# A change to a kernel

A Trainium2 kernel in raw Bass. Each change is traced through the code before it is run; then its result is given, and at the end why.

## The inputs

The reference program's inputs, by name, type and shape:

~~~text
x: float32 [32, 256, 128]
adj: float32 [32, 256, 256]
L0_gnn_epsilon: float32 []
L0_gnn_W1: float32 [128, 512]
L0_gnn_b1: float32 [512]
L0_gnn_rms_weight: float32 [512]
L0_gnn_W2: float32 [512, 128]
L0_gnn_b2: float32 [128]
L0_ffn_W_gat: float32 [128, 16]
L0_ffn_att_src: float32 [4, 4]
L0_ffn_att_dst: float32 [4, 4]
L0_ffn_b_gat: float32 [16]
L0_ffn_ln_gamma: float32 [16]
L0_ffn_ln_beta: float32 [16]
L0_ffn_W1: float32 [4, 128, 256]
L0_ffn_b1: float32 [4, 256]
L0_ffn_W2: float32 [4, 256, 128]
L0_ffn_b2: float32 [4, 128]
L0_ffn_edge_index: int32 [2, 524288]
~~~

## The kernel

This version passes the check below. Parts that the changes do not touch are left out, as marked.

~~~python
from contextlib import ExitStack
import concourse.bass as bass
from concourse import mybir
P = 128
GRAPHS, NODES, D = 32, 256, 128
H = 512
M = GRAPHS * NODES
TILES = M // P
EXPERTS, HEADS, F = 4, 4, 256
HK = HEADS * EXPERTS
EDGES = 524288
ECOLS = EDGES // P
ETILES = ECOLS + TILES
ROW = 2 * HEADS + HK
OWN = M // P
SEG, KEEP1, REAL1, GROUP2, KEEP2, SENT = 128, 56, 24, 4, 56, 320
CELL = 16
BKEYS = P * CELL
SEG_B, KEEP_B1, GROUP_B2, KEEP_B2, OWNED = 128, 40, 4, 104, 384
CHUNKS = OWNED // P
BATCH = 16
K_REAL, K_FAR = 2048, 1 << 23
SEND = 10
PART = 80
FARCOLS = (ECOLS // SEG) * KEEP1
FB = 14
GATHER = 16
ACC = HEADS + HK
LN_EPS, RMS_EPS = 1e-5, 1e-6
LOW = -1e30
HC = H // P
FC = EXPERTS * F // P
GROUP, PAIR = 2 * P, 2
ARENA = 8 * OWNED * 2 + OWNED * ROW + 12 * OWNED
GROUPS = M // GROUP
KEPT = GROUPS // 4
EO = EXPERTS * D
BLOCK, SLOTS = 3, 4
BLOCKS = (GROUPS - KEPT) // BLOCK
def build(nc, x, adj, eps, W1, b1, rms_w, W2, b2, W_gat, att_src, att_dst, b_gat, ln_g, ln_b,
          We1, be1, We2, be2, edges, out):
    fp32, i32, bf16 = mybir.dt.float32, mybir.dt.int32, mybir.dt.bfloat16
    ALU, ACT, AX = mybir.AluOpType, mybir.ActivationFunctionType, mybir.AxisListType
    ctx = ExitStack()
    with ctx:
        def sb(name, shape, dt=fp32):
            return ctx.enter_context(nc.sbuf_tensor("sb_" + name, shape, dt))
        def pb(name, shape, dt=fp32):
            return ctx.enter_context(nc.psum_tensor("ps_" + name, shape, dt))
        def sem(name):
            return ctx.enter_context(nc.semaphore(name))
        table = nc.dram_tensor("table", [M + 1, ROW], fp32, kind="Internal").ap()
        state = nc.dram_tensor("state", [M + 1, ROW], fp32, kind="Internal").ap()
# ... lines 54 to 75 left out
        outputs = nc.dram_tensor("outputs", [(GROUPS - KEPT) * P, PAIR * EO], fp32, kind="Internal").ap()
        bkeys = nc.dram_tensor("bkeys", [P * BKEYS, 1], i32, kind="Internal").ap()
        arena = sb("arena", [P, ARENA])
        def region(at):
            def take(shape, dt=fp32):
                n = 1
                for k in shape:
                    n *= k
                words = n if dt in (fp32, i32) else (n + 1) // 2
                t = arena[:, take.at:take.at + words]
                take.at += words
                assert take.at <= ARENA, take.at
                t = t if dt == fp32 else t.bitcast(dt)
                letters = "abcd"[:len(shape)]
                if len(shape) > 1:
                    t = t.rearrange(f"p ({' '.join(letters)}) -> p {' '.join(letters)}",
                                    **{c: k for c, k in zip(letters[1:], shape[1:])})
                return t
            take.at = at
            return take
        src = x2nT[:, 0:ECOLS].bitcast(i32)
        dst = x2nT[:, ECOLS:2 * ECOLS].bitcast(i32)
        take = region(0)
        sent = take([SENT])
        where = take([SENT], i32)
        adjs = take([2, 2, NODES])
        shared = take.at
        work = take([3, ECOLS // 4])
        real1 = take([ECOLS // SEG, REAL1])
        lev2 = take([ECOLS // SEG // GROUP2, KEEP2])
        rank_w = take([5, SENT])
        keys_at = 8 * OWNED * 2 + OWNED + OWNED * ROW - ECOLS
        assert take.at <= keys_at
        keys = region(keys_at)([ECOLS // SEG, SEG])
        take = region(shared)
# ... lines 111 to 117 left out
        take = region(keys_at + ECOLS)
# ... lines 119 to 122 left out
        take = region(0)
        terms = take([8, OWNED])
        ow = take([2, HEADS, OWNED])
        assert 2 * CHUNKS * 16 * OWN <= take.at
        own = take([OWNED])
        rows = take([OWNED, ROW])
        assert take.at == keys_at + ECOLS
        idxT = take([OWNED], i32)
        dloT = take([OWNED], bf16)
        take.at += OWNED // 2
        parts_at = take.at
        bi = take([OWNED], i32)
        bw = take([8, OWNED])
        backT = ow.rearrange("p a h n -> p (a h) n")
        def parts_in(at):
            return region(at)([CHUNKS, BATCH, 3, ROW], bf16)
        part_words = CHUNKS * BATCH * 3 * ROW // 2
        parts = [parts_in(parts_at), parts_in(parts_at + part_words), parts_in(8 * OWNED)]
        hot_over_terms = region(0)([CHUNKS, OWN, BATCH], bf16)
        take = region(0)
# ... lines 143 to 145 left out
        take = region(0)
        srcs = take([ETILES], i32)
        dsts = take([ETILES], i32)
        take = region(0)
# ... lines 150 to 162 left out
        valid_n = sb("valid_n", [P, 4])
# ... lines 164 to 191 left out
        late = sb("late", [P, 2 * TILES * (ROW + HK)])
        agg = late[:, 0:TILES * ROW].rearrange("p (t c) -> p t c", c=ROW)
        odd = late[0:OWN, TILES * ROW:2 * TILES * ROW].rearrange("p (t c) -> p t c", c=ROW)
        gf = late[:, 2 * TILES * ROW:TILES * (2 * ROW + HK)].rearrange("p (t c) -> p t c", c=HK)
        gw = late[:, TILES * (2 * ROW + HK):].rearrange("p (t c) -> p t c", c=HK)
        lev1 = late[:, 0:FARCOLS].rearrange("p (g n) -> p g n", n=KEEP1)
        far_i = late[:, FARCOLS:2 * FARCOLS].bitcast(i32)
        half_block = P * FB // 2
        hot_lo = [late[:, k * half_block:(k + 1) * half_block].bitcast(bf16).rearrange("p (n c) -> p n c", c=FB) for k in range(2)]
        hot_hi = [late[:, (4 + k) * half_block // 2:(5 + k) * half_block // 2].bitcast(bf16).rearrange("p (n c) -> p n c", c=FB)
                  for k in range(2)]
        hot = [late[:, 2 * TILES * ROW:2 * TILES * ROW + CHUNKS * OWN * BATCH // 2].bitcast(bf16)
               .rearrange("p (c n b) -> p c n b", c=CHUNKS, b=BATCH), hot_over_terms]
# ... lines 205 to 223 left out
        ps_B = bank_O[:, 2 * D:2 * D + 2 * ROW]
        ps_F = bank_O[:, 0:TILES]
        ps_R, ps_X = bank_S[:, 0:NODES], bank_S[:, NODES:2 * NODES]
        halfH = [ps_H[:, k, 2 * j:2 * j + 2, :].rearrange("p a b -> p (a b)") for k in range(2) for j in range(2)]
        sums = [ps_H[:, :, :, :].rearrange("p a b n -> p (a b n)").rearrange("p (g w) -> p g w", g=4), ps_four[:, :, :]]
        banks = [bank_T[:, :], bank_A[:, :]] + halfH + [bank_O[:, :], bank_S[:, :]]
        names = ["src_loaded", "prep", "sorted_", "far_ready", "sent_ready", "bzero", "iotas", "hot_built", "hot_used",
                 "far_added", "merge_in", "merge_exp", "bk_loaded", "own_prep", "own_ready", "idx_in_psum", "idx_done", "far_taken", "dlo_done", "last_loaded",
                 "terms_in_psum", "terms_ready", "own_math", "exp_in", "exp_done", "back_ready", "back_in_psum", "backT_ready",
                 "vals_made", "hots_built", "hi_ready", "rem_ready", "mid_ready", "lo_ready", "agg_in_psum", "agg_out", "odd_moved", "agg_fin", "diff_ready", "total_in_psum",
                 "redo_ready", "staged_k", "staged_i", "rows_moved", "bk_clear", "xn_ready", "adjT_in_psum", "adjT_ready", "aggT_in_psum", "aggT_ready",
                 "h_in_psum", "sq_ready", "ss_in_psum", "u_ready", "s_ready", "o_in_psum", "x1_ready",
                 "x2n_ready", "x2nT_in_psum", "x2nT_ready", "tb_in_psum", "tb_ready", "weights", "ld_gat",
                 "const_a", "const_b", "gat_w", "wcat_ready", "state_init", "pool_const",
                 "edges_loaded", "edges_ready", "zero2_done",  "idx_ready", "dstf_ready", "eq_ready", "as_in_psum",
# ... lines 239 to 246 left out
        gathered = [sem(f"gathered{p}") for p in range(2)]
        tb_stored = [sem(f"tb_stored{p}") for p in range(2)]
        src_in, dst_in, state_in, row_stored = ([sem(f"{n}{p}") for p in range(2)]
                                                for n in ("src_in", "dst_in", "state_in", "row_stored"))
        out_stored = [sem(f"out_stored{p}") for p in range(2)]
        eo_stored = [sem(f"eo_stored{p}") for p in range(2)]
        eo_loaded = [sem(f"eo_loaded{k}") for k in range(SLOTS)]
        x_t = x.rearrange("g (u q) d -> g q u d", q=P)
        adj_t = adj.rearrange("g (u q) m -> g q u m", q=P)
        out_t = out.rearrange("g (u q) d -> g q u d", q=P)
        out_g = outputs.rearrange("(g p) c -> g p c", p=P)
        out_b = outputs.rearrange("(b g p) c -> b p g c", g=BLOCK, p=P)
        tab_t = table[0:M, :].rearrange("(g u q) c -> g q u c", u=2, q=P)
        FIRST, LOOP_FROM, LOOP_TO, END = -2, 6, GRAPHS - 2, GRAPHS + 5
        def piped(eng, step):
            for i in range(FIRST, LOOP_FROM):
                step(i, i % 2)
            with eng.Fori(LOOP_FROM // 2, LOOP_TO // 2) as j:
                step(2 * j, 0)
                step(2 * j + 1, 1)
            for i in range(LOOP_TO, END):
                step(i, i % 2)
        def on(i, lag):
            return not isinstance(i, int) or 0 <= i - lag < GRAPHS
        def some(eng, semaphore, value, most=GRAPHS):
            if not isinstance(value, int):
                eng.wait_ge(semaphore, value)
            elif value > 0:
                eng.wait_ge(semaphore, value if most is None else min(value, most))
        def alone(eng):
            eng.wait_ge(s["pool_const"], 2)
        def half(i, p):
            return (i - p) // 2 if isinstance(i, int) else (i - p) >> 1
        def batch_rows(k):
            return rows.rearrange("p (c n) v -> p c n v", c=CHUNKS)[:, :, k * BATCH:(k + 1) * BATCH, :]
        COMBINE_LINKS = 1 + (EXPERTS - 1) * BLOCK * PAIR
        def combine(eng, chain, done, n, gate, first, many, outputs_of):
            eng.tensor_copy(gate[:, 0:many, :], gates[:, bass.ds(first, many), :]).then_inc(s[chain], 1)
            eng.wait_ge(s[chain], n + 1)
            for e in range(EXPERTS):
                for u in range(many):
                    row = xs[:, bass.ds(first + u, 1), :].squeeze(1)
                    if e:
                        eng.wait_ge(s[chain], n + 2 + (e - 1) * many + u)
                    last = eng.scalar_tensor_tensor(row, outputs_of(u)[:, e * D:(e + 1) * D], gate[:, u, e:e + 1], row, ALU.mult, ALU.add)
                    if e < EXPERTS - 1:
                        last.then_inc(s[chain], 1)
            last.then_inc(s[done], 1)
        block = ctx.enter_context(nc.Block())
        @block.sync
        def _(sp):
            sp.dma_start(src, edges[0, :].rearrange("(p c) -> p c", p=P)).then_inc(s["src_loaded"], 16)
            sp.dma_start(dst, edges[1, :].rearrange("(p c) -> p c", p=P)).then_inc(s["src_loaded"], 16)
            n = 0
            for to, of in (
                (w1[:, :], W1), (b1_c[:, :], b1.rearrange("(c p) -> p c", p=P)),
                (rms_c[:, :], rms_w.rearrange("(c p) -> p c", p=P)),
                (w2[:, :, :], W2.rearrange("(c p) d -> p c d", p=P)),
                (b2_r[:, :], b2[None, :]),
# ... lines 306 to 322 left out
            for k in range(8):
                sp.dma_start(bkeys.rearrange("(p c) one -> p (c one)", p=P)[:, k * 256:(k + 1) * 256], bzeros[:, :]).then_inc(s["bzero"], 16)
            def step(i, p):
                q = 1 - p
                if on(i, -2):
                    some(sp, x_loaded[p], 16 * half(i + 2, p), None)
                    sp.dma_start(xs[:, bass.ds(2 * (i + 2), 2), :], x_t[bass.ds(i + 2, 1), :, :, :][0]).then_inc(x_loaded[p], 16)
                if on(i, -1):
                    some(sp, s["adjT_in_psum"], i)
                    sp.dma_start(adjs[:, q, :, :], adj_t[bass.ds(i + 1, 1), :, :, :][0]).then_inc(adj_loaded[q], 16)
                if on(i, 5):
                    sp.wait_ge(s["tb_ready"], i - 4)
                    sp.dma_start(tab_t[bass.ds(i - 5, 1), :, :, :][0], tb[:, q, :, :]).then_inc(tb_stored[q], 16)
# ... lines 336 to 341 left out
            with nc.allow_non_contiguous_dma(reason="four columns of the table"):
                sp.dma_start(a_dst[:, :, :], table[0:M, HEADS:2 * HEADS].rearrange("(t q) c -> q t c", q=P)).then_inc(s["last_loaded"], 16)
            sp.dma_start(last_node[:, :], table[M - 1:M, :].to_broadcast([P, ROW])).then_inc(s["last_loaded"], 16)
            def ostore(g, p):
                sp.wait_ge(s["eo_used"], PAIR * g + PAIR)
                sp.dma_start(out_g[bass.ds(g, 1), :, :][0], eo[:, p, :, :].rearrange("p k c -> p (k c)")).then_inc(eo_stored[p], 16)
# ... lines 348 to 354 left out
            with sp.If(again > 0):
                sp.wait_ge(s["zero2_done"], 1)
                sp.dma_start(srcs[:, 0:ECOLS], edges[0, :].rearrange("(p c) -> p c", p=P)).then_inc(s["edges_loaded"], 16)
                sp.dma_start(dsts[:, 0:ECOLS], edges[1, :].rearrange("(p c) -> p c", p=P)).then_inc(s["edges_loaded"], 16)
                sp.dma_start(table[M:M + 1, :], zrow[0:1, :]).then_inc(s["state_init"], 16)
                sp.dma_start(state[M:M + 1, :], st0[0:1, :]).then_inc(s["state_init"], 16)
# ... lines 361 to 366 left out
            def rstore(g, n, signal):
                sp.dma_start(out_t[bass.ds(g, n), :, :, :].rearrange("g q u d -> q g u d"),
                             xs[:, bass.ds(PAIR * g, PAIR * n), :].rearrange("q (g u) d -> q g u d", g=n)).then_inc(signal, 16)
# ... lines 370 to 384 left out
        def _(pool):
# ... lines 386 to 395 left out
            pool.memset(bzeros[:, :], 0).then_inc(s["bk_clear"], 1)
            pool.iota(iota_lo[:, :, :], pattern=[[1, P], [0, FB]], base=0, channel_multiplier=0, allow_small_or_imprecise_dtypes=True).then_inc(s["iotas"], 1)
            pool.iota(iota_own[:, :], pattern=[[1, OWN]], base=0, channel_multiplier=0, allow_small_or_imprecise_dtypes=True).then_inc(s["iotas"], 1)
            pool.iota(place0[:, :], pattern=[[0, 1]], base=0, channel_multiplier=CELL, allow_small_or_imprecise_dtypes=True).then_inc(s["iotas"], 1)
            pool.iota(self_keys[:, :], pattern=[[1 << 13, OWN]], base=(K_REAL << 13) + M - 1, channel_multiplier=OWN << 13).then_inc(s["iotas"], 1)
            last_place = pool.to_reg(P * BKEYS - 1)
            pool.wait_ge(s["bzero"], 8 * 16)
            def send(j, p, n):
                pool.wait_ge(s["sent_ready"], (n >> 2) + 1)
                if not isinstance(n, int):
                    pool.wait_ge(scattered[p], 16 * SEND * n)
                pool.tensor_copy(stage_k[:, p, :], sent.bitcast(i32)[:, bass.ds(j * SEND, SEND)]).then_inc(s["staged_k"], 1)
                pool.tensor_copy(stage_w[:, p, :], where[:, bass.ds(j * SEND, SEND)]).then_inc(s["staged_k"], 1)
                both = pool.to_reg(2 * j + 2)
                alone(pool)
                pool.wait_ge(s["staged_k"], both)
                for c in range(SEND):
                    pool.indirect_dma_start(bkeys, bass.IndirectOffsetOnAxis(ap=stage_w[:, p, c:c + 1], axis=0), stage_k[:, p, c:c + 1], None,
                                            bounds_check=last_place, oob_is_err=False).then_inc(scattered[p], 16)
# ... lines 415 to 422 left out
            def fetch(j, p, n):
                pool.wait_ge(s["idx_done"], (n >> 2) + 1)
                pool.tensor_copy(stage_i[:, p, :], idxT[:, bass.ds(j * GATHER, GATHER)]).then_inc(s["staged_i"], 1)
                one = pool.to_reg(j + 1)
                alone(pool)
                pool.wait_ge(s["staged_i"], one)
                for c in range(GATHER):
                    pool.indirect_dma_start(stage_r[:, p, c, :], None, table[0:M, :], bass.IndirectOffsetOnAxis(ap=stage_i[:, p, c:c + 1], axis=0),
                                            bounds_check=last_source, oob_is_err=False).then_inc(gathered[p], 16)
            def move(j, p, n):
                pool.wait_ge(gathered[p], 16 * GATHER * (n + 1))
                pool.tensor_copy(rows[:, bass.ds(j * GATHER, GATHER), :], stage_r[:, p, :, :]).then_inc(s["rows_moved"], 1)
                pool.wait_ge(s["rows_moved"], j + 1)
            fetch(0, 0, 0)
            fetch(1, 1, 0)
            BEFORE_KEYS = (OWNED * ROW - ECOLS) // (ROW * GATHER) // 2
# ... lines 439 to 457 left out
                def gather(rows, source, column, signal):
                    pool.indirect_dma_start(rows[:, :], None, source, bass.IndirectOffsetOnAxis(ap=idx[:, column:column + 1], axis=0),
                                            bounds_check=last_row, oob_is_err=False).then_inc(signal, 16)
                def edge_tile(t, p):
                    done, indices = pool.to_reg(t + 1), pool.to_reg(2 * t + 2)
                    alone(pool)
                    pool.wait_ge(s["idx_ready"], indices)
                    gather(srow, table, 0, src_in[p])
                    gather(drow, table, 1, dst_in[p])
                    gather(strow, state, 1, state_in[p])
                    alone(pool)
                    pool.wait_ge(s["newrow_ready"], done)
                    pool.indirect_dma_start(state, bass.IndirectOffsetOnAxis(ap=sidx[:, 0:1], axis=0), newrow[:, :], None,
                                            bounds_check=last_row, oob_is_err=False).then_inc(row_stored[p], 16)
# ... lines 472 to 485 left out
        def _(pe):
# ... lines 487 to 563 left out
            def experts(g, p, outs):
                def counts(b):
                    pe.wait_ge(s["hot_built"], 4 * g + b + 1)
                    for c in range(FB):
                        last = nc.tensor.matmul(ps_F, hot_lo[b % 2][:, :, c], hot_hi[b % 2][:, :, c],
                                                start=(isinstance(g, int) and g + b + c == 0),
                                                stop=(isinstance(g, int) and g == GROUPS - 1 and b == 3 and c == FB - 1))
                    last.then_inc(s["hot_used"], 1)
                more = not isinstance(g, int) or g < GROUPS
                for k in range(PAIR):
# ... lines 574 to 604 left out
            pe.wait_ge(s["redo_ready"], 1)
            pe.wait_ge(s["rows_moved"], OWNED // GATHER)
            pe.wait_ge(s["idx_done"], CHUNKS)
            for n in range(2 * HEADS):
                for c in range(CHUNKS):
                    last = nc.tensor.transpose(banks[n % 8][:, c * P:(c + 1) * P], rows[:, c * P:(c + 1) * P, n], ident[:, :])
                last.then_inc(s["terms_in_psum"], 1)
            for k in range(2 * HEADS):
                pe.wait_ge(s["back_ready"], 1)
                pe.wait_ge(s["exp_done"], 1)
                wt = terms[:, (k + HEADS) % (2 * HEADS), :]
                for c in range(CHUNKS):
                    last = nc.tensor.transpose(banks[k][:, c * P:(c + 1) * P], wt[:, c * P:(c + 1) * P], ident[:, :])
                last.then_inc(s["back_in_psum"], 1)
            for k in range(P // BATCH):
                pe.wait_ge(s["hots_built"], k + 1)
# ... lines 621 to 632 left out
                def edge_tile(t, p, j):
                    pe.wait_ge(s["dstf_ready"], t + 1)
                    pe.wait_ge(src_in[p], 16 * j + 16)
                    nc.tensor.matmul(bank_T[:, 0:P], dstf[:, 0:1].to_broadcast([P, P]), ident[:, :], start=True, stop=True)
                    for h in range(HEADS):
                        last = nc.tensor.matmul(halfH[0][:, h * P:(h + 1) * P], srow[:, h:h + 1].to_broadcast([P, P]),
                                                ident[:, :], start=True, stop=True)
                    last.then_inc(s["as_in_psum"], 1)
                    pe.wait_ge(s["vals_ready"], t + 1)
                    nc.tensor.matmul(bank_S[:, 0:ACC], eq[:, :], vals[:, :], start=True, stop=True).then_inc(s["sum_in_psum"], 1)
                with pe.Fori(0, ETILES // 2) as j:
                    edge_tile(2 * j, 0, j)
                    edge_tile(2 * j + 1, 1, j)
        @block.scalar
        def _(act):
            act.wait_ge(s["weights"], 16 * 16)
            act.wait_ge(s["pool_const"], 2)
            def step(i, p):
                q = 1 - p
                if on(i, 1):
                    act.wait_ge(s["h_in_psum"], i)
                    some(act, s["ss_in_psum"], i - 2)
                    for c in range(HC):
                        last = nc.scalar.activation(sq[:, q, c, :], ps_H[:, q, c, :], ACT.Square, bias=b1_c[:, c:c + 1])
                    last.then_inc(s["sq_ready"], 1)
                if on(i, 0):
                    act.wait_ge(s["aggT_in_psum"], i + 1)
                    some(act, s["h_in_psum"], i - 1)
                    nc.scalar.activation(aggT[:, p, :], ps_A, ACT.Identity).then_inc(s["aggT_ready"], 1)
                if on(i, 2):
                    act.wait_ge(s["rb_in_psum"], i - 1)
                    some(act, s["x2nT_in_psum"], i - 3)
                    some(act, s["u_ready"], i - 2)
                    nc.scalar.activation(rb[:, :], ps_R, ACT.Identity).then_inc(s["rb_ready"], 1)
                if on(i, 4):
                    act.wait_ge(s["x2nT_in_psum"], i - 3)
                    some(act, s["tb_in_psum"], i - 5)
                    nc.scalar.activation(x2nTc[:, p, :], ps_X, ACT.Identity)
                    nc.scalar.activation(x2nT[:, bass.ds((i - 4) * NODES, NODES)], ps_X,
                                         ACT.Identity).then_inc(s["x2nT_ready"], 1)
                if on(i, 2):
                    act.wait_ge(s["u_ready"], i - 1)
                    some(act, s["o_in_psum"], i - 3)
                    for c in range(HC):
                        last = nc.scalar.activation(ss[:, p, c, :], uu[:, p, c, :], ACT.Silu, scale=rms_c[:, c:c + 1])
                    last.then_inc(s["s_ready"], 1)
            piped(act, step)
            def experts(g, p):
                some(act, s["eo_in_psum"], 2 * g - 2, None)
                for e in range(EXPERTS):
                    act.wait_ge(s["hh_in_psum"], 4 * g + e + 1)
                    for c in range(2):
                        last = nc.scalar.activation(hh[p][:, 2 * e + c, :], halfH[e][:, c * GROUP:(c + 1) * GROUP], ACT.Gelu,
                                                    bias=be1_c[:, 2 * e + c:2 * e + c + 1])
                    last.then_inc(s["hh_ready"], 1)
# ... lines 688 to 691 left out
                experts(2 * j + 1, 1)
            for n in range(8):
                act.wait_ge(s["terms_in_psum"], n + 1)
                nc.scalar.activation(terms[:, n, :], banks[n][:, 0:OWNED], ACT.Identity).then_inc(s["terms_ready"], 1)
            act.wait_ge(s["exp_in"], 1)
            nc.scalar.activation(terms[:, 0:HEADS, :], terms[:, 0:HEADS, :], ACT.Exp).then_inc(s["exp_done"], 1)
            for k in range(2 * HEADS):
                act.wait_ge(s["back_in_psum"], k + 1)
                nc.scalar.activation(backT[:, k, :], banks[k][:, 0:OWNED], ACT.Identity).then_inc(s["backT_ready"], 1)
            act.wait_ge(s["vals_made"], 1)
            def hi(k):
                if k >= 3:
                    act.wait_ge(s["agg_in_psum"], k - 2)
                nc.scalar.activation(parts[k % 3][:, :, :, 0, :], batch_rows(k), ACT.Identity).then_inc(s["hi_ready"], 1)
            hi(0)
            hi(1)
            for k in range(P // BATCH):
                act.wait_ge(s["rem_ready"], k + 1)
                nc.scalar.activation(parts[k % 3][:, :, :, 1, :], batch_rows(k), ACT.Identity).then_inc(s["mid_ready"], 1)
                if k + 2 < P // BATCH:
                    hi(k + 2)
# ... lines 713 to 734 left out
        def _(dve):
            V = nc.vector
            prep_n = [0]
            def plink(ins):
                prep_n[0] += 1
                ins.then_inc(s["prep"], 1)
                dve.wait_ge(s["prep"], prep_n[0])
            dve.wait_ge(s["src_loaded"], 32)
            w = [work[:, k, :] for k in range(3)]
            for c in range(4):
                kc = keys.rearrange("p g n -> p (g n)")[:, c * ECOLS // 4:(c + 1) * ECOLS // 4].bitcast(i32)
                sc_, dc = (m[:, c * ECOLS // 4:(c + 1) * ECOLS // 4] for m in (src, dst))
                plink(V.tensor_scalar(w[0], dc, float(M), None, ALU.is_lt))
                V.reduce_sum(valid_n[:, c:c + 1], w[0], AX.X)
                plink(V.scalar_tensor_tensor(w[1], sc_, float(M - 1), w[0], ALU.is_lt, ALU.mult))
                plink(V.tensor_tensor(w[2], w[0], w[1], ALU.subtract))
                plink(V.scalar_tensor_tensor(w[2], dc, float(K_FAR), w[2], ALU.add, ALU.mult))
                plink(V.tensor_tensor(w[0], sc_, w[1], ALU.mult))
                plink(V.tensor_tensor(w[2].bitcast(i32), w[2], w[0], ALU.add))
                plink(V.scalar_tensor_tensor(dc, dc, float(K_REAL), w[1], ALU.add, ALU.mult))
                plink(V.scalar_tensor_tensor(kc, dc, 13, w[2].bitcast(i32), ALU.logical_shift_left, ALU.bitwise_or))
            sorts = [0]
            def top(sources, outs, passes):
                for n in range(passes):
                    marks = []
                    for x_, o in zip(sources, outs):
                        V.max(o[:, 8 * n:8 * n + 8], x_).then_inc(s["sorted_"], 1)
                        sorts[0] += 1
                        marks.append(sorts[0])
                    for x_, o, mark in zip(sources, outs, marks):
                        dve.wait_ge(s["sorted_"], mark)
                        V.match_replace(x_, o[:, 8 * n:8 * n + 8], x_, 0.0).then_inc(s["sorted_"], 1)
                        sorts[0] += 1
                    dve.wait_ge(s["sorted_"], sorts[0])
            def take_keys(first, past):
                for g in range(0, ECOLS // SEG, 4):
                    top([keys[:, g + u, :] for u in range(4)], [lev1[:, g + u, first:past] for u in range(4)], (past - first) // 8)
# ... lines 772 to 779 left out
            V.memset(same[:, 0:1], 0.0)
            dve.wait_ge(s["iotas"], 4)
            for k in range(SENT // PART):
                first, past = k * PART, (k + 1) * PART
# ... lines 784 to 793 left out
                plink(V.tensor_tensor(place[:, at], place[:, at], bad[:, at], ALU.add))
                V.tensor_scalar(where[:, at], place[:, at], place0[:, 0:1], None, ALU.add).then_inc(s["sent_ready"], 1)
            setup = [0]
            def link1(ins):
                setup[0] += 1
                ins.then_inc(s["setup_chain"], 1)
                dve.wait_ge(s["setup_chain"], setup[0])
# ... lines 801 to 805 left out
            for k in range(2):
                link1(V.tensor_tensor(watt[:, k, :], wcat[:, 2 * HEADS:ROW], att_r[:, k, :], ALU.mult))
                V.reduce_sum(wcat[:, k * HEADS:(k + 1) * HEADS],
                             watt[:, k, :].rearrange("p (h k) -> p h k", h=HEADS), AX.X).then_inc(s["wcat_ready"], 1)
            link1(V.memset(var[:, :], 1.0))
            def link(name, value, ins):
                ins.then_inc(s[name], 1)
                dve.wait_ge(s[name], value)
            def mean_var(k, n, src, stats, mvs):
                for u in range(2):
                    last = V.bn_stats(stats[:, u, :], src[u])
                last.then_inc(s[f"{k}_stats"], 1)
                alone(dve)
                dve.wait_ge(s[f"{k}_stats"], n)
                for u in range(2):
                    last = V.bn_aggr(mvs[:, u, :], stats[:, u, :])
                last.then_inc(s[f"{k}_mv"], 1)
            def rsqrt(name, v, y, w, scratch, count, fillers=()):
                n, fillers = [0], list(fillers)
                def chain(ins):
                    n[0] += 1
                    ins.then_inc(s[name], 1)
                    if fillers:
                        fillers.pop(0)()
                    dve.wait_ge(s[name], count * NEWTON_LINKS + n[0])
# ... lines 831 to 841 left out
            NEWTON_LINKS = 10
            def tiles(g):
                return [xs[:, bass.ds(2 * g + u, 1), :].squeeze(1) for u in range(2)]
# ... lines 845 to 865 left out
                    def table_out():
                        dve.wait_ge(s["tb_in_psum"], i - 4)
                        some(dve, tb_stored[q], 16 * half(i - 5, q), None)
                        V.tensor_copy(tb[:, q, :, :], ps_B.rearrange("p (u c) -> p u c", u=2)).then_inc(s["tb_ready"], 1)
                    fillers.append(table_out)
                if on(i, -2):
                    def load_stats():
                        alone(dve)
                        dve.wait_ge(x_loaded[p], 16 * half(i + 2, p) + 16)
                        V.bn_stats(st[:, 0, :], tiles(i + 2)[0])
                    def aggregate():
                        alone(dve)
                        dve.wait_ge(s["ln1_stats"], i + 3)
                        V.bn_aggr(mv[:, p, 0, :], st[:, 0, :])
# ... lines 880 to 921 left out
            def slink(ins):
                own_n[0] += 1
                ins.then_inc(s["own_prep"], 1)
                dve.wait_ge(s["own_prep"], own_n[0])
# ... lines 926 to 964 left out
            def hot_block(b, k):
                if not isinstance(b, int) or b < FARCOLS // FB:
                    some(dve, s["hot_used"], b - 1, None)
                    V.tensor_tensor(hot_lo[k], far_lo[:, bass.ds(b * FB, FB)].unsqueeze(1).to_broadcast([P, P, FB]),
                                    iota_lo[:, :, :], ALU.is_equal)
                    V.tensor_tensor(hot_hi[k], far_hi[:, bass.ds(b * FB, FB)].unsqueeze(1).to_broadcast([P, OWN, FB]),
                                    iota_lo[:, 0:OWN, :], ALU.is_equal).then_inc(s["hot_built"], 1)
            def hots(g):
                for k in range(PAIR):
                    hot_block(4 * g + 2 * k + 2, 0)
                    if not isinstance(g, int) or g > 0:
                        eout(g - 1, k)
                    hot_block(4 * g + 2 * k + 3, 1)
            def eout(g, k):
                dve.wait_ge(s["eo_in_psum"], PAIR * g + k + 1)
                V.tensor_tensor(eout.to(g, k), obank[k], be2_r[:, :], ALU.add).then_inc(s["eo_used"], 1)
            def in_buffer(p):
                return lambda g, k: eo[:, p, k, :]
            def kept(g, k):
                return eo_kept[:, bass.ds(PAIR * (g - GROUPS + KEPT) + k, 1), :].squeeze(1)
# ... lines 985 to 1000 left out
            hots(GROUPS - 1)
            eout(GROUPS - 1, 0)
            eout(GROUPS - 1, 1)
            dve.wait_ge(s["hot_used"], 4 * GROUPS)
            V.tensor_copy(far[:, :], ps_F).then_inc(s["far_added"], 1)
            dve.wait_ge(s["far_added"], 1)
            V.reduce_sum(count[:, 1:2], valid_n[:, :], AX.X)
            slink(V.reduce_sum(count[:, 2:3], far[:, :], AX.X))
            slink(V.tensor_tensor(count[:, 3:4], count[:, 0:1], count[:, 1:2], ALU.add))
            slink(V.tensor_tensor(count[:, 3:4], count[:, 3:4], count[:, 2:3], ALU.subtract))
            V.tensor_scalar(count[:, 3:4], count[:, 3:4], float(OWN - OWNED), None, ALU.add).then_inc(s["diff_ready"], 1)
            dve.wait_ge(s["total_in_psum"], 1)
            V.tensor_scalar(redo[:, :], bank_S[:, 0:1], 0.5, None, ALU.is_gt).then_inc(s["redo_ready"], 1)
            far_s, far_h = last_node[:, 0:HEADS], last_node[:, 2 * HEADS:ROW]
            NH = [P, TILES, HEADS]
# ... lines 1016 to 1025 left out
            def hots_of(k):
                for c in range(CHUNKS):
                    last = V.tensor_tensor(hot[k % 2][:, c, :, :],
                                           dloT[:, c * P + BATCH * k:c * P + BATCH * (k + 1)].unsqueeze(1).to_broadcast([P, OWN, BATCH]),
                                           iota_batch, ALU.is_equal)
                last.then_inc(s["hots_built"], 1)
            slink(V.tensor_copy(iota_batch, iota_own[:, :].unsqueeze(2).to_broadcast([P, OWN, BATCH])))
            hots_of(0)
            SH = [P, HEADS, OWNED]
            def each(m):
                return m.unsqueeze(1).to_broadcast(SH)
            a_s, a_d = terms[:, 0:HEADS, :], terms[:, HEADS:2 * HEADS, :]
            w0, w1_ = (ow[:, k, :, :] for k in range(2))
            dve.wait_ge(s["terms_ready"], 8)
            slink(V.tensor_tensor(a_d, a_d, each(self_), ALU.mult))
            for h in range(HEADS):
# ... lines 1042 to 1049 left out
            slink(V.tensor_tensor(a_s, a_s, w0, ALU.add))
            slink(V.tensor_tensor(w1_, w1_, w0, ALU.add))
            slink(V.scalar_tensor_tensor(a_s, a_s, 0.2, a_s, ALU.mult, ALU.max))
            slink(V.scalar_tensor_tensor(w1_, w1_, 0.2, w1_, ALU.mult, ALU.max))
            V.tensor_tensor(a_s, a_s, w1_, ALU.subtract).then_inc(s["exp_in"], 1)
            V.tensor_tensor(a_d, w1_, each(self_), ALU.mult).then_inc(s["back_ready"], 1)
            dve.wait_ge(s["backT_ready"], 8)
            for h in range(HEADS):
                at = slice(2 * HEADS + h * EXPERTS, 2 * HEADS + (h + 1) * EXPERTS)
                V.tensor_tensor(rows[:, :, at], rows[:, :, at],
                                backT[:, HEADS + h, :].unsqueeze(2).to_broadcast([P, OWNED, EXPERTS]), ALU.mult)
            V.tensor_copy(rows[:, :, 0:2 * HEADS].rearrange("p n k -> p k n"), backT).then_inc(s["vals_made"], 1)
            def remainder(k):
                dve.wait_ge(s["hi_ready"], k + 1)
                V.tensor_tensor(batch_rows(k), batch_rows(k), parts[k % 3][:, :, :, 0, :], ALU.subtract).then_inc(s["rem_ready"], 1)
            def lowest(k):
                dve.wait_ge(s["mid_ready"], k + 1)
                V.tensor_tensor(parts[k % 3][:, :, :, 2, :], batch_rows(k), parts[k % 3][:, :, :, 1, :], ALU.subtract).then_inc(s["lo_ready"], 1)
            def take_bank(k):
                dve.wait_ge(s["agg_in_psum"], k + 1)
                by_part = sums[k % 2][0:OWN, :, 0:4 * 3 * ROW].rearrange("p g (t u s v) -> p g t u s v", u=2, s=3, v=ROW)
                tiles_ = slice(BATCH // 2 * k, BATCH // 2 * (k + 1))
                outs = [m[0:OWN, tiles_, :].rearrange("p (g t) v -> p g t v", g=4) for m in (agg, odd)]
                for u, o in enumerate(outs):
                    last = V.reduce_sum(o, by_part[:, :, :, u, :, :].rearrange("p g t s v -> p g t v s"), AX.X)
                last.then_inc(s["agg_out"], 1)
            hots_of(1)
            remainder(0)
            for k in range(P // BATCH):
                if k + 1 < P // BATCH:
                    remainder(k + 1)
                lowest(k)
                if k >= 1:
# ... lines 1083 to 1090 left out
            V.tensor_tensor(old_m, old_m, a_dst[:, :, :], ALU.subtract)
            V.tensor_tensor(far_e[:, :, :], far_e[:, :, :], a_dst[:, :, :], ALU.subtract).then_inc(s["merge_in"], 1)
            dve.wait_ge(s["merge_exp"], 1)
            V.tensor_tensor(den_n, den_n, old_m, ALU.mult)
# ... lines 1095 to 1105 left out
            with dve.If(again > 0):
                V.memset(zero2[:, :], 0.0).then_inc(s["zero2_done"], 1)
                dve.wait_ge(s["edges_loaded"], 32)
                V.tensor_scalar(srcs[:, 0:ECOLS], srcs[:, 0:ECOLS], M - 1, None, ALU.min).then_inc(s["edges_ready"], 1)
                V.tensor_scalar(dsts[:, 0:ECOLS], dsts[:, 0:ECOLS], M, None, ALU.min).then_inc(s["edges_ready"], 1)
                dve.wait_ge(s["edges_ready"], 2)
                dve.wait_ge(s["iota_done"], 2)
                LINKS = 11
                def edge_tile(t, p, j):
                    k = [0]
                    def chain(ins):
                        k[0] += 1
                        ins.then_inc(s["edge_chain"], 1)
                        dve.wait_ge(s["edge_chain"], LINKS * t + k[0])
                    some(dve, row_stored[1 - p], 16 * j + 16 * p, None)
                    V.tensor_copy(idx[:, 0:1], srcs[:, bass.ds(t, 1)]).then_inc(s["idx_ready"], 1)
                    V.tensor_copy(idx[:, 1:2], dsts[:, bass.ds(t, 1)]).then_inc(s["idx_ready"], 1)
                    V.tensor_copy(dstf[:, :], dsts[:, bass.ds(t, 1)]).then_inc(s["dstf_ready"], 1)
                    dve.wait_ge(s["dstf_ready"], t + 1)
                    dve.wait_ge(s["as_in_psum"], t + 1)
                    V.tensor_scalar(eq[:, :], bank_T[:, 0:P], dstf[:, 0:1], None, ALU.is_equal).then_inc(s["eq_ready"], 1)
                    dve.wait_ge(s["eq_ready"], t + 1)
                    chain(V.tensor_scalar(pen[:, :], eq[:, :], -1.0, -LOW, ALU.add, ALU.mult))
                    chain(V.tensor_tensor(masked[:, :, :], halfH[0].rearrange("p (h n) -> p h n", h=HEADS),
                                          pen[:, :].unsqueeze(1).to_broadcast([P, HEADS, P]), ALU.add))
                    chain(V.reduce_max(small[:, 0, :], masked[:, :, :], AX.X))
                    for signal in (src_in, dst_in, state_in):
                        dve.wait_ge(signal[p], 16 * j + 16)
                    V.tensor_tensor(small[:, 1, :], srow[:, 0:HEADS], drow[:, HEADS:2 * HEADS], ALU.add)
                    chain(V.tensor_tensor(small[:, 0, :], small[:, 0, :], drow[:, HEADS:2 * HEADS], ALU.add))
                    chain(V.scalar_tensor_tensor(small[:, 6:8, :], small[:, 0:2, :], 0.2, small[:, 0:2, :], ALU.mult, ALU.max))
                    chain(V.tensor_tensor(newrow[:, 0:HEADS], small[:, 6, :], strow[:, 0:HEADS], ALU.max))
                    V.tensor_tensor(small[:, 2, :], small[:, 7, :], newrow[:, 0:HEADS], ALU.subtract)
                    V.tensor_tensor(small[:, 3, :], strow[:, 0:HEADS], newrow[:, 0:HEADS], ALU.subtract).then_inc(s["mnew_ready"], 1)
                    chain(V.tensor_tensor(masked[:, 0, :], eq[:, :], lower[:, :], ALU.mult))
                    chain(V.reduce_sum(lead[:, 0:1], masked[:, 0, :], AX.X))
                    chain(V.tensor_scalar(lead[:, 1:2], lead[:, 0:1], 1.0, float(1 << 20), ALU.min, ALU.mult))
                    V.tensor_tensor(sidx[:, :], lead[:, 1:2], dstf[:, :], ALU.add)
                    dve.wait_ge(s["ee_ready"], t + 1)
                    V.tensor_copy(vals[:, 0:HEADS], small[:, 4, :])
                    V.tensor_tensor(vals[:, HEADS:ACC].rearrange("p (h k) -> p h k", h=HEADS),
                                    srow[:, 2 * HEADS:ROW].rearrange("p (h k) -> p h k", h=HEADS),
                                    small[:, 4, :].unsqueeze(2).to_broadcast([P, HEADS, EXPERTS]), ALU.mult).then_inc(s["vals_ready"], 1)
                    V.tensor_tensor(newrow[:, HEADS:2 * HEADS], strow[:, HEADS:2 * HEADS], small[:, 5, :], ALU.mult)
                    chain(V.tensor_tensor(newrow[:, 2 * HEADS:ROW].rearrange("p (h k) -> p h k", h=HEADS),
                                          strow[:, 2 * HEADS:ROW].rearrange("p (h k) -> p h k", h=HEADS),
                                          small[:, 5, :].unsqueeze(2).to_broadcast([P, HEADS, EXPERTS]), ALU.mult))
                    dve.wait_ge(s["sum_in_psum"], t + 1)
                    chain(V.tensor_tensor(newrow[:, HEADS:ROW], newrow[:, HEADS:ROW], bank_S[:, 0:ACC], ALU.add))
                    V.tensor_copy(lead[:, 2:3], lead[:, 0:1]).then_inc(s["newrow_ready"], 1)
                    assert k[0] == LINKS, k[0]
# ... lines 1157 to 1163 left out
            def glink(ins):
                gates_n[0] += 1
                ins.then_inc(s["gate_chain"], 1)
                dve.wait_ge(s["gate_chain"], gates_n[0])
            def heads(t):
                return t.rearrange("p t (h k) -> p t h k", h=HEADS)
            def over(t, shape, axis):
                return t.unsqueeze(axis).to_broadcast(shape)
# ... lines 1172 to 1202 left out
            glink(V.reduce_max(mean, sc[:, :, :], AX.X))
            V.tensor_tensor(sc[:, :, :], sc[:, :, :], over(mean, [P, TILES, EXPERTS], 2), ALU.subtract).then_inc(s["gates_e"], 1)
            dve.wait_ge(s["gates_exp"], 1)
            glink(V.tensor_tensor(gates[:, :, :], gates[:, :, :], cnt, ALU.mult))
            glink(V.reduce_sum(mean, gates[:, :, :], AX.X))
            glink(V.reciprocal(mean, mean))
            V.tensor_tensor(gates[:, :, :], gates[:, :, :], over(mean, [P, TILES, EXPERTS], 2), ALU.mult).then_inc(s["gates_ready"], 1)
            dve.wait_ge(s["gates_ready"], 1)
            with dve.Fori(0, BLOCKS // SLOTS) as j:
# ... lines 1212 to 1215 left out
_INS = ["x", "adj", "L0_gnn_epsilon", "L0_gnn_W1", "L0_gnn_b1", "L0_gnn_rms_weight", "L0_gnn_W2", "L0_gnn_b2",
        "L0_ffn_W_gat", "L0_ffn_att_src", "L0_ffn_att_dst", "L0_ffn_b_gat", "L0_ffn_ln_gamma", "L0_ffn_ln_beta",
        "L0_ffn_W1", "L0_ffn_b1", "L0_ffn_W2", "L0_ffn_b2", "L0_ffn_edge_index"]
def kernel(**inputs):
# ... lines 1220 to 1225 left out
    for name in _INS:
# ... lines 1227 to 1230 left out
        args.append(nc.dram_tensor(f"in_{name}", a.shape, mb.dt.from_np(a.dtype), kind="ExternalInput").ap())
    args.append(nc.dram_tensor("out_x", (GRAPHS, NODES, D), mb.dt.float32, kind="ExternalOutput").ap())
# ... lines 1233 to 1236 left out
~~~

## The check

Each version is built for the chip and then run in the instruction-level simulator with its race detector on. The run must end, and the outputs must be finite and agree with the reference within bounds. A version can fail by a data race, a semaphore race, a deadlock, NaN or inf, wrong values, a read of memory that it has not written, or a refusal by the build. The simulator fills memory that was never written with NaN and refuses most reads of bytes that still belong to an earlier tile. The race detector takes semaphore waits and drains, with what follows from them, as order. Queue order serves between TensorE's matmuls and transposes, except in the row-tile case below; on another engine it does not order a compute instruction's write after an earlier compute instruction's read, whatever the distance. It also counts as data races, when nothing orders them, two engines on one PSUM bank and 32-partition quadrant, reads included; two matmuls from different row tiles of one tiling mode into one bank and quadrant; and two Pool instructions in which different Q7 cores both read or both write the same 16 partitions, the cores being counted from each operand's start partition. A wait on an engine's compute instruction covers its earlier compute instructions. Most reads of SBUF or PSUM bytes last written under another tensor's name are refused, padding included.

## Change 1, to the kernel above

~~~diff
--- before.py
+++ after.py
@@ -11,6 +11,7 @@
 EDGES = 524288
 ECOLS = EDGES // P
 ETILES = ECOLS + TILES
+QUARTER = ECOLS // 4
 ROW = 2 * HEADS + HK
 OWN = M // P
 SEG, KEEP1, REAL1, GROUP2, KEEP2, SENT = 128, 56, 24, 4, 56, 320
@@ -100,7 +101,8 @@
         where = take([SENT], i32)
         adjs = take([2, 2, NODES])
         shared = take.at
-        work = take([3, ECOLS // 4])
+        work = take([3, QUARTER])
+        valid = take([4, QUARTER])
         real1 = take([ECOLS // SEG, REAL1])
         lev2 = take([ECOLS // SEG // GROUP2, KEEP2])
         rank_w = take([5, SENT])
@@ -133,7 +135,6 @@
         parts_at = take.at
         bi = take([OWNED], i32)
         bw = take([8, OWNED])
-        backT = ow.rearrange("p a h n -> p (a h) n")
         def parts_in(at):
             return region(at)([CHUNKS, BATCH, 3, ROW], bf16)
         part_words = CHUNKS * BATCH * 3 * ROW // 2
@@ -195,6 +196,7 @@
         gf = late[:, 2 * TILES * ROW:TILES * (2 * ROW + HK)].rearrange("p (t c) -> p t c", c=HK)
         gw = late[:, TILES * (2 * ROW + HK):].rearrange("p (t c) -> p t c", c=HK)
         lev1 = late[:, 0:FARCOLS].rearrange("p (g n) -> p g n", n=KEEP1)
+        counted = late[:, 2 * FARCOLS:2 * FARCOLS + QUARTER]
         far_i = late[:, FARCOLS:2 * FARCOLS].bitcast(i32)
         half_block = P * FB // 2
         hot_lo = [late[:, k * half_block:(k + 1) * half_block].bitcast(bf16).rearrange("p (n c) -> p n c", c=FB) for k in range(2)]
@@ -227,9 +229,9 @@
         halfH = [ps_H[:, k, 2 * j:2 * j + 2, :].rearrange("p a b -> p (a b)") for k in range(2) for j in range(2)]
         sums = [ps_H[:, :, :, :].rearrange("p a b n -> p (a b n)").rearrange("p (g w) -> p g w", g=4), ps_four[:, :, :]]
         banks = [bank_T[:, :], bank_A[:, :]] + halfH + [bank_O[:, :], bank_S[:, :]]
-        names = ["src_loaded", "prep", "sorted_", "far_ready", "sent_ready", "bzero", "iotas", "hot_built", "hot_used",
+        names = ["valid_ready", "valid_counted", "prep", "sorted_", "far_ready", "sent_ready", "bzero", "iotas", "hot_built", "hot_used",
                  "far_added", "merge_in", "merge_exp", "bk_loaded", "own_prep", "own_ready", "idx_in_psum", "idx_done", "far_taken", "dlo_done", "last_loaded",
-                 "terms_in_psum", "terms_ready", "own_math", "exp_in", "exp_done", "back_ready", "back_in_psum", "backT_ready",
+                 "terms_in_psum", "terms_ready", "own_math", "exp_in", "exp_done", "back_ready", "back_in_psum", "weights_back", "maxima_back",
                  "vals_made", "hots_built", "hi_ready", "rem_ready", "mid_ready", "lo_ready", "agg_in_psum", "agg_out", "odd_moved", "agg_fin", "diff_ready", "total_in_psum",
                  "redo_ready", "staged_k", "staged_i", "rows_moved", "bk_clear", "xn_ready", "adjT_in_psum", "adjT_ready", "aggT_in_psum", "aggT_ready",
                  "h_in_psum", "sq_ready", "ss_in_psum", "u_ready", "s_ready", "o_in_psum", "x1_ready",
@@ -250,6 +252,7 @@
                                                 for n in ("src_in", "dst_in", "state_in", "row_stored"))
         out_stored = [sem(f"out_stored{p}") for p in range(2)]
         eo_stored = [sem(f"eo_stored{p}") for p in range(2)]
+        quarter_loaded = [sem(f"quarter_loaded{k}") for k in range(4)]
         eo_loaded = [sem(f"eo_loaded{k}") for k in range(SLOTS)]
         x_t = x.rearrange("g (u q) d -> g q u d", q=P)
         adj_t = adj.rearrange("g (u q) m -> g q u m", q=P)
@@ -295,8 +298,10 @@
         block = ctx.enter_context(nc.Block())
         @block.sync
         def _(sp):
-            sp.dma_start(src, edges[0, :].rearrange("(p c) -> p c", p=P)).then_inc(s["src_loaded"], 16)
-            sp.dma_start(dst, edges[1, :].rearrange("(p c) -> p c", p=P)).then_inc(s["src_loaded"], 16)
+            for c in range(4):
+                for k, m in enumerate((src, dst)):
+                    sp.dma_start(m[:, c * QUARTER:(c + 1) * QUARTER],
+                                 edges[k, :].rearrange("(p c) -> p c", p=P)[:, c * QUARTER:(c + 1) * QUARTER]).then_inc(quarter_loaded[c], 16)
             n = 0
             for to, of in (
                 (w1[:, :], W1), (b1_c[:, :], b1.rearrange("(c p) -> p c", p=P)),
@@ -611,7 +616,8 @@
                 last.then_inc(s["terms_in_psum"], 1)
             for k in range(2 * HEADS):
                 pe.wait_ge(s["back_ready"], 1)
-                pe.wait_ge(s["exp_done"], 1)
+                if k == HEADS:
+                    pe.wait_ge(s["exp_done"], 1)
                 wt = terms[:, (k + HEADS) % (2 * HEADS), :]
                 for c in range(CHUNKS):
                     last = nc.tensor.transpose(banks[k][:, c * P:(c + 1) * P], wt[:, c * P:(c + 1) * P], ident[:, :])
@@ -645,6 +651,11 @@
                     edge_tile(2 * j + 1, 1, j)
         @block.scalar
         def _(act):
+            for c in range(4):
+                act.wait_ge(s["valid_ready"], c + 1)
+                if c:
+                    act.wait_ge(s["valid_counted"], c)
+                nc.scalar.activation(counted, valid[:, c, :], ACT.Identity, accum_out=valid_n[:, c:c + 1]).then_inc(s["valid_counted"], 1)
             act.wait_ge(s["weights"], 16 * 16)
             act.wait_ge(s["pool_const"], 2)
             def step(i, p):
@@ -695,9 +706,11 @@
                 nc.scalar.activation(terms[:, n, :], banks[n][:, 0:OWNED], ACT.Identity).then_inc(s["terms_ready"], 1)
             act.wait_ge(s["exp_in"], 1)
             nc.scalar.activation(terms[:, 0:HEADS, :], terms[:, 0:HEADS, :], ACT.Exp).then_inc(s["exp_done"], 1)
-            for k in range(2 * HEADS):
+            for k in range(HEADS, 2 * HEADS):
                 act.wait_ge(s["back_in_psum"], k + 1)
-                nc.scalar.activation(backT[:, k, :], banks[k][:, 0:OWNED], ACT.Identity).then_inc(s["backT_ready"], 1)
+                nc.scalar.activation(rows[:, :, k], banks[k][:, 0:OWNED], ACT.Identity).then_inc(s["weights_back"], 1)
+            for k in range(HEADS):
+                nc.scalar.activation(rows[:, :, k], banks[k][:, 0:OWNED], ACT.Identity).then_inc(s["maxima_back"], 1)
             act.wait_ge(s["vals_made"], 1)
             def hi(k):
                 if k >= 3:
@@ -739,19 +752,20 @@
                 prep_n[0] += 1
                 ins.then_inc(s["prep"], 1)
                 dve.wait_ge(s["prep"], prep_n[0])
-            dve.wait_ge(s["src_loaded"], 32)
             w = [work[:, k, :] for k in range(3)]
             for c in range(4):
-                kc = keys.rearrange("p g n -> p (g n)")[:, c * ECOLS // 4:(c + 1) * ECOLS // 4].bitcast(i32)
-                sc_, dc = (m[:, c * ECOLS // 4:(c + 1) * ECOLS // 4] for m in (src, dst))
-                plink(V.tensor_scalar(w[0], dc, float(M), None, ALU.is_lt))
-                V.reduce_sum(valid_n[:, c:c + 1], w[0], AX.X)
-                plink(V.scalar_tensor_tensor(w[1], sc_, float(M - 1), w[0], ALU.is_lt, ALU.mult))
-                plink(V.tensor_tensor(w[2], w[0], w[1], ALU.subtract))
+                dve.wait_ge(quarter_loaded[c], 32)
+                at = slice(c * QUARTER, (c + 1) * QUARTER)
+                kc = keys.rearrange("p g n -> p (g n)")[:, at].bitcast(i32)
+                sc_, dc, vc = src[:, at], dst[:, at], valid[:, c, :]
+                V.tensor_scalar(vc, dc, float(M), None, ALU.is_lt).then_inc(s["valid_ready"], 1)
+                dve.wait_ge(s["valid_ready"], c + 1)
+                plink(V.scalar_tensor_tensor(w[1], sc_, float(M - 1), vc, ALU.is_lt, ALU.mult))
+                V.tensor_tensor(w[0], sc_, w[1], ALU.mult)
+                plink(V.tensor_tensor(w[2], vc, w[1], ALU.subtract))
                 plink(V.scalar_tensor_tensor(w[2], dc, float(K_FAR), w[2], ALU.add, ALU.mult))
-                plink(V.tensor_tensor(w[0], sc_, w[1], ALU.mult))
+                V.scalar_tensor_tensor(dc, dc, float(K_REAL), w[1], ALU.add, ALU.mult)
                 plink(V.tensor_tensor(w[2].bitcast(i32), w[2], w[0], ALU.add))
-                plink(V.scalar_tensor_tensor(dc, dc, float(K_REAL), w[1], ALU.add, ALU.mult))
                 plink(V.scalar_tensor_tensor(kc, dc, 13, w[2].bitcast(i32), ALU.logical_shift_left, ALU.bitwise_or))
             sorts = [0]
             def top(sources, outs, passes):
@@ -1004,6 +1018,7 @@
             dve.wait_ge(s["hot_used"], 4 * GROUPS)
             V.tensor_copy(far[:, :], ps_F).then_inc(s["far_added"], 1)
             dve.wait_ge(s["far_added"], 1)
+            dve.wait_ge(s["valid_counted"], 4)
             V.reduce_sum(count[:, 1:2], valid_n[:, :], AX.X)
             slink(V.reduce_sum(count[:, 2:3], far[:, :], AX.X))
             slink(V.tensor_tensor(count[:, 3:4], count[:, 0:1], count[:, 1:2], ALU.add))
@@ -1053,12 +1068,12 @@
             slink(V.scalar_tensor_tensor(w1_, w1_, 0.2, w1_, ALU.mult, ALU.max))
             V.tensor_tensor(a_s, a_s, w1_, ALU.subtract).then_inc(s["exp_in"], 1)
             V.tensor_tensor(a_d, w1_, each(self_), ALU.mult).then_inc(s["back_ready"], 1)
-            dve.wait_ge(s["backT_ready"], 8)
             for h in range(HEADS):
                 at = slice(2 * HEADS + h * EXPERTS, 2 * HEADS + (h + 1) * EXPERTS)
-                V.tensor_tensor(rows[:, :, at], rows[:, :, at],
-                                backT[:, HEADS + h, :].unsqueeze(2).to_broadcast([P, OWNED, EXPERTS]), ALU.mult)
-            V.tensor_copy(rows[:, :, 0:2 * HEADS].rearrange("p n k -> p k n"), backT).then_inc(s["vals_made"], 1)
+                dve.wait_ge(s["weights_back"], h + 1)
+                last = V.tensor_tensor(rows[:, :, at], rows[:, :, at],
+                                       rows[:, :, HEADS + h].unsqueeze(2).to_broadcast([P, OWNED, EXPERTS]), ALU.mult)
+            last.then_inc(s["vals_made"], 1)
             def remainder(k):
                 dve.wait_ge(s["hi_ready"], k + 1)
                 V.tensor_tensor(batch_rows(k), batch_rows(k), parts[k % 3][:, :, :, 0, :], ALU.subtract).then_inc(s["rem_ready"], 1)
@@ -1073,6 +1088,7 @@
                 for u, o in enumerate(outs):
                     last = V.reduce_sum(o, by_part[:, :, :, u, :, :].rearrange("p g t s v -> p g t v s"), AX.X)
                 last.then_inc(s["agg_out"], 1)
+            dve.wait_ge(s["maxima_back"], HEADS)
             hots_of(1)
             remainder(0)
             for k in range(P // BATCH):
~~~

### Trace

1. Hunks in order.
 - `QUARTER` = 4096 // 4 = 1024.
 - The arena gains `valid` [4, 1024] after `work`, moving `real1`, `lev2` and `rank_w`. `backT` is dropped.
 - `counted` is a 1024-word view of `late`.
 - Names: `src_loaded` and `backT_ready` go. `valid_ready`, `valid_counted`, `weights_back`, `maxima_back` and four `quarter_loaded` come.
 - SP loads `src`/`dst` by quarters.
 - PE waits `exp_done` only at k == HEADS.
 - ACT counts valid edges with `accum_out`, and copies banks into `rows[:, :, k]` instead of `backT`.
 - DVE prep is reordered and waits per quarter. `count` waits `valid_counted` 4. The multiply reads `rows[:, :, HEADS + h]`. The copy of `backT` goes. A wait on `maxima_back` comes before `hots_of(1)`.

2. Arena space. `sent` 320, `where` 320, `adjs` 1024: `shared` = 1664. `work` 3072 → 4736, `valid` 4096 → 8832, `real1` 768 → 9600, `lev2` 448 → 10048, `rank_w` 1600 → 11648. `keys_at` = 6144 + 384 + 9216 − 4096 = 11648. The assertion `take.at <= keys_at` holds with equality, so the layout builds.

3. Do tiles overlaid from `region(shared)` meet `valid` (words 4736 to 8832) while ACT still reads it? Those tiles are in left-out lines 111 to 117, so this is not decided here. Any wait on a later ACT increment, such as `aggT_ready`, covers the four counting instructions. Other printed tiles from `region(0)`, among them `terms`, `ow`, `own`, `rows`, `srcs` and `dsts`, come into use far later.

4. `counted` is words 3584 to 4608 of `late` (5120 words). `lev1` is 0 to 1792, `far_i` 1792 to 3584, `hot_lo`/`hot_hi` end at 2688: no overlap. `hot[0]` is 3072 to 4608 and overlaps, but DVE passes `dve.wait_ge(s["valid_counted"], 4)` before `hots_of(0)`. ACT's rewrite of `counted` at c = 1, 2, 3 waits `valid_counted` c. `valid_n` is read by DVE after that count of 4. The ScalarE tables page of the Trainium skill says that the accumulator output adds the fp32 results along the free dim; counts up to 1024 are exact. Closed.

5. Loads. Each `quarter_loaded[c]` gets two increments of 16 and is waited at 32, the full total, so neither DMA can stand in for the other. DVE, at c, reads only columns c*1024 to (c+1)*1024. Closed.

6. Prep, one quarter. `vc` is written and waited through `valid_ready` c+1. `w[1]` is linked. `w[0] = sc_*w[1]` is unlinked, but the next `plink` wait on `w[2]` covers it. `w[2] = (dc + K_FAR)*w[2]` is linked, so its read of `dc` is finished before `dc` is overwritten. The `dc` write is covered by the link on the `w[2]+w[0]` sum, before `kc` reads `dc`. In the next quarter `w[1]` and `w[0]` are rewritten after all their readers were waited. Values match the old formula. The link count is kept by `prep_n`. ACT needs only `valid_ready`, which DVE raises without waiting for ACT, so no cycle. Closed.

7. PE without `exp_done` for k = 0..3: `wt` is `terms[4..7]`, which is `a_d`, made by the instruction carrying `back_ready`. ACT's `Exp` touches only `terms[0..3]`. Banks 0..7 were read by ACT under `terms_ready` 8, which DVE awaited before `back_ready`, so the rewrite is ordered. At k = 4 the wait on `exp_done` precedes the read of `terms[0]`. Closed.

8. ACT into `rows`. For k = 4 the wait is `back_in_psum` 5; for k = 7 it is 8, which covers banks 0..3 for the second loop. Contents match: bank k went to `backT[:, k, :]` and then column k of `rows`; now it goes there directly. PE's earlier reads of those columns ended by `terms_in_psum` 8, awaited by ACT.

9. DVE multiply at h reads column HEADS + h after `weights_back` h + 1: h = 0 needs column 4 written, h = 3 needs column 7. ACT meanwhile writes other columns, disjoint words. Would interleaving be flagged? The old code already lets ACT read `batch_rows(2)` beside DVE's write of `batch_rows(1)`, whose spans interleave over the three chunks. No shared word, closed.

10. `hots_of(1)` overwrites `terms[0..3]` (words 0 to 1536). PE's reads of them end with `back_in_psum` 8, awaited by ACT at k = 7 before `weights_back` 4, awaited by DVE. Closed.

11. Who orders columns 0..3 of `rows` for ACT's own next reads? ACT issues:
 - four copies to `rows[:, :, 4..7]`, `weights_back` 1..4;
 - four copies to `rows[:, :, 0..3]`, `maxima_back` 1..4;
 - `act.wait_ge(s["vals_made"], 1)`;
 - `hi(0)`, which reads `batch_rows(0)`: rows 0..15 of each chunk, all 24 columns, so columns 0..3 too.

 Before the change DVE wrote columns 0..7 in the `tensor_copy` that raised `vals_made`, so this wait ordered them. Now `vals_made` is raised by the last multiply, whose strongest wait is `weights_back` 4. That covers ACT's copies for k = 4..7 and nothing later on ACT; the maxima copies are issued after the fourth `weights_back` increment.

12. Does another wait supply the missing edge? `dve.wait_ge(s["maxima_back"], HEADS)` stands after the `vals_made` increment, on DVE, so it feeds nothing that ACT awaits before `hi(0)`. `hi(0)` and `hi(1)` have k < 3, so `agg_in_psum` is not waited. ACT never waits `maxima_back`. PE's increments awaited by ACT end at `back_in_psum` 8, earlier than the copies.

13. Does queue order on ACT suffice? The check takes waits and drains as order, with a queue-order exception named for TensorE. The VectorE page of the Trainium skill reports stale same-engine reads after writes with no semaphore between, and includes a ScalarE accumulator output used as the next op's scale. It does not measure an ordinary ScalarE output read by ScalarE. Here the copy for k = 3 is the ACT instruction immediately before `hi(0)`, with only a sequencer wait between, and the two share 48 words of every partition. The kernel elsewhere guards even ACT's rewrite of `counted` with `valid_counted`.

14. The remaining place: DVE's `remainder(0)` writes `batch_rows(0)` after `maxima_back` 4 and `hi_ready` 1, so DVE is ordered. Only ACT's reading of its own maxima is not.

15. Ranking. The overlay of step 3 is unseen and not relied on. The unordered write and read of `rows[:, :, 0..3]` between ACT's maxima copies and `hi(0)` exists on every schedule, since no chain of waits joins them. Values would likely agree in a simple in-order execution, so the detector would be the one to object. The forecast is a data race, with a pass possible only if ACT's queue order counts for a read after a write.

Verdict before the run: it fails with a data race (chance of passing: 14 in 100).

### Result

The version failed with a data race.

~~~text
RaceCondition: Single-core race (core 0)
READ(sb_arena) without proper synchronization with prior op WRITE(sb_arena) which is Activation instruction #658, but this READ is only synchronized with Activation instructions through #657.
Prior Instruction I-3220 : ACT Activation out=[dt.float32@sb_arena_set+6528:[[19968, 128], [24, 384]]] in=[dt.float32@ps_four_set:[[2048, 128], [1, 384]], 0, 1, 0] func=ActivationFunctionType.Identity  update:S[maxima_back]++1
Current Instruction I-3225 : ACT Activation wait:S[vals_made]>=1 out=[dt.bfloat16@sb_arena_set+33024:[[39936, 128], [72, 48], [1, 24]]] in=[dt.float32@sb_arena_set+6528:[[19968, 128], [3072, 3], [1, 384]], 0, 1, 0] func=ActivationFunctionType.Identity  update:S[hi_ready]++1
~~~

## Trying a fix

Step 11 found it: I-3220, ACT #658, raises `maxima_back` and writes column 0 of `rows` (offset 6528); I-3225 is `hi(0)`, synchronized only through #657. ACT must await its own four copies; `maxima_back` at `HEADS` before `hi(0)` supplies that for every later batch too.

~~~diff
--- before.py
+++ after.py
@@ -712,4 +712,5 @@
             for k in range(HEADS):
                 nc.scalar.activation(rows[:, :, k], banks[k][:, 0:OWNED], ACT.Identity).then_inc(s["maxima_back"], 1)
+            act.wait_ge(s["maxima_back"], HEADS)
             act.wait_ge(s["vals_made"], 1)
             def hi(k):
~~~

The four increments of `maxima_back` precede the new wait on ACT and need only PE's banks, already awaited, so the count of 4 is reachable and no cycle forms. `hi(0)` then follows all writes of columns 0 to 3, and `vals_made` still orders the other columns. No space changes. The remaining risk is a later fault hidden by the stop at I-3225, perhaps in left-out PE waits on the reused banks; a pass is much likelier. Chance of passing: 91 in 100.

The patched version passed the check.

The pass confirms that the wait on `maxima_back` gives `hi(0)` the missing order; the count of 4 is reached, and no hidden fault shows in the simulator (the patched version was not run on a chip). The patch cures the fault. It gives up only overlap between ACT's last maxima copies and `hi(0)`; DVE's multiplies may still run beside those copies. The forecast's left-out PE waits were a guess. No other printed place needs mending.

## Why change 1 failed

The deciding rule comes from the check's text: waits and drains give order, and among compute instructions queue order serves only between TensorE's matmuls and transposes, except in the row-tile case. Before the change, DVE's copy of `backT` into columns 0 to 7 raised `vals_made`, so ACT's one wait covered every column.

Chip harm is unclear (not run). ScalarE's queue is strict FIFO, yet back-to-back ACTIVATEs overlap by about 93 ns. The VectorE page measures stale reads where a ScalarE accumulator output is the next op's `scale` operand; `hi(0)` reads an ordinary output as its input, so carrying that result over to it would be an inference.

The trace in hindsight. Steps 11 to 13 decided it, and they hold. Recounted: the arena sum of 11648, `counted` at 3584 to 4608, the 48 shared words, and `weights_back` 4 as the last ACT edge behind `vals_made`. Step 13 singled out the copy for k = 3, and the message names the one for k = 0, an earlier write of the same unordered group.

The result settles step 13's doubt for the check: queue order on ACT does not count for a read after a write. Step 3 rested on left-out lines; the pass of the patched version shows no fault there in the simulator. Step 15's remark that values would likely agree was a guess, and no run shows it.

To carry over. When a producer's writes move from one engine to another, recheck every wait that relied on the old producer's increment, including waits on the new writer's own engine. For the check, an ACT read of bytes that ACT wrote needs a wait whose chain covers that write, or a drain between the two.
